# A change to a kernel

A Trainium2 kernel in raw Bass. Each change is traced through the code before it is run; then its result is given, and at the end why.

## The inputs

From the reference program:

~~~python
kernel_name = 'mk_rec_standalone_d1_rec_r8_f2e3e9'
_drawn_inputs = setup_inputs
def setup_inputs(seed: int=0):
    np.random.seed(seed)
    _w = jnp.asarray
    def _rec_inputs():
        import jax
        import jax.numpy as jnp
        _rk = jax.random.key(seed)
        r_sequence_ids = jax.random.randint(jax.random.fold_in(_rk, 1), (512, 200), 35, 109962, jnp.int32)
        return r_sequence_ids
    r_sequence_ids = _rec_inputs()
    def _L0_rec_setup():
        import jax, jax.numpy as jnp
        import numpy as np
        N_ITEMS = 12500
        HIDDEN = 512
        BATCH = 64
        SEQ = 200
        key = jax.random.key(seed)
        k1, k2, k3 = jax.random.split(key, 3)
        sequence_ids = jax.random.randint(k1, (BATCH, SEQ), 0, 13750, dtype=jnp.int64 if jax.config.jax_enable_x64 else jnp.int32)
        emb_table = jax.random.normal(k2, (N_ITEMS, HIDDEN), dtype=jnp.float32) * 0.02
        proj_w = jax.random.normal(k3, (HIDDEN, N_ITEMS), dtype=jnp.float32) * 0.02
        proj_b = jnp.zeros((N_ITEMS,), dtype=jnp.float32)
        return {'sequence_ids': sequence_ids, 'emb_table': emb_table, 'proj_w': proj_w, 'proj_b': proj_b}
    _L0_rec_all = _L0_rec_setup()
    _L0_rec_in = {k: v for k, v in _L0_rec_all.items() if k in ('emb_table', 'proj_w', 'proj_b')}
    del _L0_rec_all
    return {'r_sequence_ids': r_sequence_ids, 'L0_rec_emb_table': _L0_rec_in['emb_table'], 'L0_rec_proj_w': _L0_rec_in['proj_w'], 'L0_rec_proj_b': _L0_rec_in['proj_b']}
def setup_inputs(seed=0):
    import zlib
    import numpy as np
    out = dict(_drawn_inputs(seed))
    spreads = {'L0_rec_proj_b': (0.0, 0.1)}
    factors = {'L0_rec_emb_table': 2.919, 'L0_rec_proj_w': 2.915}
    for name, (base, spread) in spreads.items():
        noise = np.random.default_rng([zlib.crc32(name.encode()), seed]).standard_normal(out[name].shape)
        drawn = base * np.exp(spread * noise) if base else spread * noise
        out[name] = jnp.asarray(drawn.astype(out[name].dtype))
    for name, factor in factors.items():
        out[name] = (out[name] * factor).astype(out[name].dtype)
    return out
~~~

## The kernel

This version passes the check below. Parts that the changes do not touch are left out, as marked.

~~~python
from contextlib import ExitStack
import concourse.bass as bass
from concourse import mybir
ALU = mybir.AluOpType
ACT = mybir.ActivationFunctionType
AX = mybir.AxisListType
F32 = mybir.dt.float32
F32R = mybir.dt.float32r
I32 = mybir.dt.int32
U32 = mybir.dt.uint32
P = 128
PAIR = 2
SLOTS = 8
HALF = SLOTS // 2
LEFT, RIGHT, ALL = range(HALF), range(HALF, SLOTS), range(SLOTS)
RING = 5
LOW = 32
def build_program(nc, ids_dram, table_dram, weight_dram, bias_dram, out_dram):
    users, seq = ids_dram.shape
    items, hidden = table_dram.shape
    tiles = users // P
# ... lines 22 to 33 stand in the diff
        def ps(name, shape):
            return ctx.enter_context(nc.psum_tensor(name, shape, F32))
        def sem(name):
            return ctx.enter_context(nc.semaphore(name))
        ids = sb("ids", [P, tiles, seq], I32)
        keys = sb("keys", [P, tiles, seq], F32)
        top = sb("top", [P, tiles, SLOTS], F32)
        pick = sb("pick", [P, tiles, 2, SLOTS], I32)
        keep = sb("keep", [P, tiles, 2, SLOTS], F32)
        first = sb("first", [P, 2, SLOTS], F32)
        count = sb("count", [P, tiles], F32)
        denom = sb("denom", [P, tiles], F32)
        share = sb("share", [P, tiles], F32)
        most = sb("most", [1, tiles], F32)
        within = sb("within", [1, tiles], F32)
        most_up = sb("most_up", [1, tiles], I32)
# ... lines 50 to 59 stand in the diff
        w_hi = sb("w_hi", [P, RING, depth, chunk], F32R)
        w_lo = sb("w_lo", [P, RING, depth, chunk], F32R)
        out_sb = sb("out_sb", [P, RING, chunk], F32)
        bias_parts = sb("bias_parts", [P, steps, chunk], F32R)
        bias_flat = bias_parts[:, :, :].rearrange("p i n -> p (i n)")
# ... lines 65 to 73 stand in the diff
        out_ps = [ps(f"out_ps{b}", [P, chunk]) for b in range(RING)]
        user_ps = [ps(f"user_ps{t}", [P, depth, P]) for t in range(PAIR)]
        count_ps = ps("count_ps", [P, tiles * P])
        ids_landed = sem("ids_landed")
        bias_landed = sem("bias_landed")
        ramps_made = sem("ramps_made")
        keys_made = sem("keys_made")
        counted = sem("counted")
        count_steps = sem("count_steps")
        bias_cleared = sem("bias_cleared")
        pick_row_steps = sem("pick_row_steps")
        ident_made = sem("ident_made")
        bias_rounded = sem("bias_rounded")
        counts_turned = sem("counts_turned")
        rounds_ready = sem("rounds_ready")
        sorted_steps = [sem(f"sorted_steps{q}") for q in range(tiles)]
# ... lines 90 to 95 stand in the diff
        mean_turned = [sem(f"mean_turned{q}") for q in range(tiles)]
        user_hi_ready = [sem(f"user_hi_ready{q}") for q in range(tiles)]
        user_lo_ready = [sem(f"user_lo_ready{q}") for q in range(tiles)]
        w_landed = [sem(f"w_landed{j}") for j in range(RING)]
        w_hi_ready = [sem(f"w_hi_ready{j}") for j in range(RING)]
        w_lo_ready = [sem(f"w_lo_ready{j}") for j in range(RING)]
        out_summed = [sem(f"out_summed{b}") for b in range(RING)]
        out_copied = [sem(f"out_copied{b}") for b in range(RING)]
        out_stored = [sem(f"out_stored{b}") for b in range(RING)]
        bias_row_landed = sem("bias_row_landed")
        spreads_started = sem("spreads_started")
        bias_wide_ready = [sem(f"bias_wide_ready{j}") for j in range(RING)]
        w_view = weight_dram.rearrange("(k p) n -> p k n", p=P)
# ... lines 109 to 118 stand in the diff
            n = len(leg[0]) * j + t
            return n % RING, n // RING
        def place_first(leg, j, t):
            return j, t
        def uses(leg, i, before):
            return i * len(leg[0]) + (leg[1] + before)
        def columns(leg, i, j):
# ... lines 126 to 137 stand in the diff
        def _(sp):
# ... lines 139 to 149 stand in the diff
                sp.wait_ge(w_lo_ready[j], n)
                sp.dma_start(w_raw[:, j], w_view[:, :, columns(leg, i, j)]).then_inc(w_landed[j], 16)
            def load_bias(leg, i, m):
                if not (isinstance(m, int) and m == 0):
# ... lines 154 to 160 stand in the diff
            sp.wait_ge(mean_steps[tiles - 1], 1)
# ... lines 162 to 177 stand in the diff
                        rows[:, h, k, :], None, table_dram,
                        bass.IndirectOffsetOnAxis(pick[:, q, h, k:k + 1].bitcast(U32), 0),
                        bounds_check=items - 1, oob_is_err=False).then_inc(row_landed[q][h][k], 16)
# ... lines 181 to 211 stand in the diff
                pool.wait_ge(bias_row_landed, m * 16 + 16)
                for j in range(RING):
                    if last_leg is None:
                        pool.wait_ge(mean_steps[tiles - 1], 1)
                    else:
                        width = len(last_leg[0])
                        b, before = place(last_leg, j, width - 1)
                        pool.wait_ge(out_copied[b], uses(last_leg, last, before + 2 - width))
                    pool.sem_inc(spreads_started, 1)
                    pool.partition_broadcast(bias_wide[:, j, :], bias_row[:, j * chunk:(j + 1) * chunk]
                                             ).then_inc(bias_wide_ready[j], 1)
            def rest(q):
# ... lines 224 to 228 left out
                with pool.If(n_doubles[q] > 0):
# ... lines 230 to 233 left out
                    pool.wait_ge(rows_added[q], n_doubles[q] * (2 * SLOTS) + late_rounds * SLOTS)
                    pool.sem_inc(gathers_started, 1)
# ... lines 236 to 240 left out
            pool.wait_ge(rows_added[2], (late_rounds - 1) * SLOTS)
            start_round(3, half(3, 0), 0)
            gather(3, half(3, 0), ALL)
            pool.wait_ge(rows_added[2], n_halves[2] * HALF)
            pool.sem_inc(gathers_started, 1)
            start_round(3, half(3, 1), 0)
            gather(3, half(3, 1), ALL)
            for r in range(2, late_rounds - 1):
                start_round(3, half(3, r), r // 2)
                gather(3, half(3, r), ALL)
            rest(3)
# ... lines 252 to 260 stand in the diff
            pe.wait_ge(ident_made, 1)
            for q in range(tiles):
# ... lines 263 to 268 stand in the diff
                    mm = pe.transpose(user_ps[q % PAIR][:, k, :], acc[:, q % PAIR, 0, k * P:(k + 1) * P], ident[:, :])
                mm.then_inc(mean_turned[q], 1)
            def user_parts_ready(q):
                pe.wait_ge(user_hi_ready[q], 1)
                pe.wait_ge(user_lo_ready[q], 1)
            def project(leg, i, j, t, b, before):
# ... lines 275 to 277 left out
                pe.wait_ge(out_copied[b], uses(leg, i, before) + 1)
# ... lines 279 to 281 left out
                for k in range(depth):
                    hi, lo = user_hi[:, q, k, :], user_lo[:, q, k, :]
                    pe.matmul(out_ps[b][:, :], hi, w_hi[:, j, k, :], start=(not forth and k == 0), stop=False)
                    pe.matmul(out_ps[b][:, :], hi, w_lo[:, j, k, :], start=False, stop=False)
                    mm = pe.matmul(out_ps[b][:, :], lo, w_hi[:, j, k, :], start=False, stop=(k == depth - 1))
                mm.then_inc(out_summed[b], 1)
            def project_step(leg, i, turn=None):
                for j in range(RING):
                    if turn is not None and j == RING - 1:
# ... lines 291 to 317 stand in the diff
                act.sem_inc(out_copied[b], 1)
                act.sem_inc(out_stored[b], 16)
            def take_high(leg, i, j, where=place):
                if leg is None:
                    act.wait_ge(w_landed[j], 16)
                else:
                    act.wait_ge(w_landed[j], (i + (leg[2] + 1)) * 16 + 16)
                    b, before = where(leg, j, len(leg[0]) - 1)
                    act.wait_ge(out_summed[b], uses(leg, i, before) + 1)
                act.activation(w_hi[:, j], w_raw[:, j], ACT.Copy).then_inc(w_hi_ready[j], 1)
            def user_high(q):
                act.wait_ge(mean_turned[q], 1)
                act.activation(user_hi[:, q], user_ps[q % PAIR][:, :, :], ACT.Copy).then_inc(user_hi_ready[q], 1)
            def copy_out(leg, i, b, before):
                act.wait_ge(out_summed[b], uses(leg, i, before) + 1)
                act.wait_ge(out_stored[b], uses(leg, i, before) * 16 + 16)
                act.activation(out_sb[:, b, :], out_ps[b][:, :], ACT.Copy).then_inc(out_copied[b], 1)
            def store(leg, i, j, t, b, before):
                act.wait_ge(out_copied[b], uses(leg, i, before) + 2)
                q = leg[0][t]
                act.dma_start(out_dram[q * P:(q + 1) * P, columns(leg, i, j)], out_sb[:, b, :]
                              ).then_inc(out_stored[b], 16)
            def forth_step(leg, i, turned=None):
                width = len(leg[0])
                for j in range(RING):
# ... lines 343 to 349 stand in the diff
                        store(leg, i, j, t, *place(leg, j, t))
            def back_step(leg, i, more=True):
                for j in range(RING):
                    if more:
                        take_high(leg, i, j)
                    for t in range(len(leg[0])):
                        store(leg, i, j, t, *place(leg, j, t))
            act.wait_ge(bias_cleared, 1)
            act.wait_ge(bias_landed, 32)
            for lo in (0, LOW):
                act.activation(bias_parts[lo:lo + RING], bias_raw[lo:lo + RING], ACT.Copy).then_inc(bias_rounded, 1)
            for j in range(RING):
# ... lines 362 to 388 stand in the diff
        def _(dve):
            taken = [[0] for _ in range(tiles)]
            ROUND_STEPS = 3
            def step(q, ins):
                taken[q][0] += 1
                ins.then_inc(sorted_steps[q], 1)
            def settled(q, base=0):
                dve.wait_ge(sorted_steps[q], base + taken[q][0])
            def refill(q, h, base=0):
                dve.tensor_scalar(pick[:, q, h, :], top[:, q, :], -1.0, float(items), ALU.mult, ALU.add
                                  ).then_inc(picks_ready[q][h], 1)
                step(q, dve.match_replace(keys[:, q, :], top[:, q, :], keys[:, q, :], 0.0))
                settled(q, base)
                step(q, dve.tensor_scalar(keep[:, q, h, :], pick[:, q, h, :], float(items), None, ALU.is_lt))
                step(q, dve.max(top[:, q, :], keys[:, q, :]))
            def first_refill(q, h):
# ... lines 405 to 412 left out
                step(q, dve.max(top[:, q, :], keys[:, q, :]))
            def add_rows(q, h, used, r, slots, between={}):
                for k in slots:
                    row, weight, total = rows[:, h, k, :], keep[:, q, h, k:k + 1], acc[:, q % PAIR, k % 2, :]
                    dve.wait_ge(row_landed[q][h][k], 16 * used + 16)
                    if isinstance(r, int) and r == 0 and k < 2:
                        dve.tensor_scalar(total, row, weight, None, ALU.mult).then_inc(rows_added[q], 1)
                    else:
# ... lines 421 to 430 stand in the diff
            def add_round(q, h, used, r, between={}):
                if isinstance(r, int) and r == 0:
                    settled(q)
                add_rows(q, h, used, r, ALL, between)
                end_round(q, h, r)
            def take_low(n, j):
# ... lines 437 to 442 stand in the diff
                dve.wait_ge(mean_steps[q], 1)
                dve.tensor_scalar(total, total, share[:, q:q + 1], None, ALU.mult).then_inc(mean_steps[q], 1)
            def user_low(q):
                dve.wait_ge(user_hi_ready[q], 1)
                dve.tensor_tensor(user_lo[:, q], user_ps[q % PAIR][:, :, :], user_hi[:, q].bitcast(F32), ALU.subtract
# ... lines 448 to 453 left out
            step(0, dve.max(top[:, 0, :], keys[:, 0, :]))
            dve.wait_ge(keys_made, 2)
            dve.tensor_scalar(valid, keys[:, :, :], 0.0, None, ALU.is_gt).then_inc(counted, 1)
            first_refill(0, 0)
            first_refill(0, 1)
# ... lines 459 to 531 stand in the diff
            def half_round(q, r, part):
                add_rows(q, half(q, r), r // 2, r, (LEFT, RIGHT)[part])
                if part == 1:
                    end_round(q, half(q, r), r)
            def rest(q):
                last = late_rounds - 1
                add_rows(q, half(q, last), last // 2, last, LEFT)
                with dve.If(n_halves[q] > 2 * last + 1):
                    add_rows(q, half(q, last), last // 2, last, RIGHT)
                    end_round(q, half(q, last), last)
                with dve.If(n_doubles[q] > 0):
                    with dve.Fori(0, n_doubles[q]) as d:
                        for r in (late_rounds, late_rounds + 1):
                            add_round(q, half(q, r), d + r // 2, d * 2 + r)
                dve.wait_ge(rows_added[q], last * SLOTS + HALF)
# ... lines 547 to 575 stand in the diff
            mean(3)
            user_low(3)
            def add_bias(leg, i, m, j, b, before):
                dve.wait_ge(bias_wide_ready[j], m + 1)
                dve.wait_ge(out_stored[b], uses(leg, i, before) * 16 + 16)
                dve.wait_ge(out_summed[b], uses(leg, i, before) + 1)
                dve.tensor_tensor(out_sb[:, b, :], out_ps[b][:, :], bias_wide[:, j, :], ALU.add
                                  ).then_inc(out_copied[b], 1)
            def back_step(leg, i, m, more=True):
                for j in range(RING):
                    for t in range(len(leg[0])):
                        add_bias(leg, i, m, j, *place(leg, j, t))
                    if more:
# ... lines 589 to 597 stand in the diff
    from concourse.bass_utils import run_bass_kernel_spmd
    given = {"ids": r_sequence_ids, "table": L0_rec_emb_table, "weight": L0_rec_proj_w, "bias": L0_rec_proj_b}
    arrays = {f"{name}_dram": np.ascontiguousarray(a) for name, a in given.items()}
    nc = bacc.Bacc("TRN2", target_bir_lowering=False, num_devices=1)
    args = [nc.dram_tensor(name, a.shape, mybir.dt.from_np(a.dtype), kind="ExternalInput").ap()
            for name, a in arrays.items()]
# ... lines 604 to 608 left out
~~~

## The check

Each version is built for the chip and then run in the instruction-level simulator with its race detector on. The run must end, and the outputs must be finite and agree with the reference within bounds. A version can fail by a data race, a semaphore race, a deadlock, NaN or inf, wrong values, a read of memory that it has not written, or a refusal by the build. The simulator fills memory that was never written with NaN and refuses most reads of bytes that still belong to an earlier tile. The race detector takes semaphore waits and drains, with what follows from them, as order. Queue order serves between TensorE's matmuls and transposes, except in the row-tile case below; on another engine it does not order a compute instruction's write after an earlier compute instruction's read, whatever the distance. It also counts as data races, when nothing orders them, two engines on one PSUM bank and 32-partition quadrant, reads included; two matmuls from different row tiles of one tiling mode into one bank and quadrant; and two Pool instructions in which different Q7 cores both read or both write the same 16 partitions, the cores being counted from each operand's start partition. A wait on an engine's compute instruction covers its earlier compute instructions. Most reads of SBUF or PSUM bytes last written under another tensor's name are refused, padding included.

## Change 1, to the kernel above

~~~diff
--- before.py
+++ after.py
@@ -22,12 +22,12 @@
     depth = hidden // P
     chunk = items // (RING * RING)
     steps = items // (chunk * RING)
-    early = 3
-    late = steps - early
-    assert chunk * RING * steps == items and chunk <= 512 and chunk % 2 == 0 and tiles == 4 and steps == 5
-    first_rounds = 2
+    late = 2
+    middle = steps - 2 - late
+    assert chunk * RING * steps == items and chunk <= 512 and chunk % 2 == 0 and tiles == 4 and middle == 1
+    first_rounds = (3, 2)
     late_rounds = 5
-    assert max(first_rounds + 1, late_rounds) * SLOTS <= seq
+    assert max(first_rounds[0] + 1, late_rounds) * SLOTS <= seq
     with ExitStack() as ctx:
         def sb(name, shape, dt):
             return ctx.enter_context(nc.sbuf_tensor(name, shape, dt))
@@ -50,10 +50,10 @@
         halves = sb("halves", [1, tiles], I32)
         loops_up = sb("loops_up", [1, tiles], I32)
         loops = sb("loops", [1, tiles], I32)
-        left_added = sb("left_added", [1, 1], I32)
         valid = ids[:, :, :].bitcast(F32)
         rows = sb("rows", [P, 2, SLOTS, hidden], F32)
         acc = sb("acc", [P, PAIR, 2, hidden], F32)
+        diagonals = acc[:, 1, :, :].rearrange("p a n -> p (a n)").rearrange("p (k m) -> p k m", m=P)
         user_hi = sb("user_hi", [P, tiles, depth, P], F32R)
         user_lo = sb("user_lo", [P, tiles, depth, P], F32R)
         w_raw = sb("w_raw", [P, RING, depth, chunk], F32)
@@ -65,9 +65,11 @@
         bias_raw = out_sb[:, :, :]
         pick_row = sb("pick_row", [P, RING, P], F32R)
         ident = sb("ident", [P, P], F32)
-        ramp = acc[:, 0, :, :].rearrange("p a n -> p (a n)")[:, 0:RING * P].bitcast(I32)
-        pick_low = acc[:, 1, :, :].rearrange("p a n -> p (a n)")[:, 0:RING * P]
-        ramp_sq = acc[:, 1, :, :].rearrange("p a n -> p (a n)")[:, RING * P:RING * P + P].bitcast(I32)
+        share_diagonal = sb("share_diagonal", [P, P], F32)
+        room = w_raw[:, RING - 1, :, :].rearrange("p k n -> p (k n)")
+        ramp = room[:, 0:RING * P].bitcast(I32)
+        pick_low = room[:, RING * P:2 * RING * P]
+        ramp_sq = room[:, 2 * RING * P:(2 * RING + 1) * P].bitcast(I32)
         bias_wide = rows[:, 0, :, :].rearrange("p k n -> p (k n)")[:, 0:RING * chunk].rearrange(
             "p (j n) -> p j n", n=chunk)
         bias_row = rows[0:1, 1, :, :].rearrange("p k n -> p (k n)")[:, 0:RING * chunk]
@@ -90,6 +92,10 @@
         picks_ready = [[sem(f"picks_ready{q}_{h}") for h in range(2)] for q in range(tiles)]
         row_landed = [[[sem(f"row_landed{q}_{h}_{k}") for k in range(SLOTS)] for h in range(2)]
                       for q in range(tiles)]
+        acc_cleared = sem("acc_cleared")
+        diagonals_ready = sem("diagonals_ready")
+        share_diagonal_ready = sem("share_diagonal_ready")
+        rows_summed = sem("rows_summed")
         gathers_started = sem("gathers_started")
         rows_added = [sem(f"rows_added{q}") for q in range(tiles)]
         mean_steps = [sem(f"mean_steps{q}") for q in range(tiles)]
@@ -109,10 +115,13 @@
         bias_view = bias_dram.rearrange("(i j n) -> j i n", j=RING, n=chunk)
         bias_line = bias_dram.rearrange("(o n) -> o n", o=1)
         block = ctx.enter_context(nc.Block())
-        FORTH_EARLY = ((0, 1), 0, 0, 0, 1)
-        FORTH_LATE = ((0, 1, 2), 2 * early, early, early, 1)
-        BACK_LATE = ((3,), 2 * early + 3 * late, steps - 1, steps - 1, -1)
-        BACK_EARLY = ((2, 3), 2 * early + 4 * late, steps - 1 + late, early - 1, -1)
+        FIRST = ((0,), 0, 0, 0, 1)
+        SECOND = ((0, 1), 1, 1, 1, 1)
+        MIDDLE = ((0, 1), 3, 2, 2, 1)
+        LATE = ((0, 1, 2), 3 + 2 * middle, 2 + middle, 2 + middle, 1)
+        BACK_LATE = ((3,), 3 + 2 * middle + 3 * late, steps - 1, steps - 1, -1)
+        BACK_MIDDLE = ((2, 3), 3 + 2 * middle + 4 * late, steps - 1 + late, steps - 1 - late, -1)
+        BACK_FIRST = ((1, 2, 3), 5 + 4 * middle + 4 * late, 2 * steps - 2, 0, -1)
         all_uses = 4 * steps
         loads = steps - 1 + steps
         def place(leg, j, t):
@@ -126,12 +135,12 @@
             return bass.ds(i * (leg[4] * RING * chunk) + (leg[3] * RING + j) * chunk, chunk)
         def half(q, r):
             return (r + (q == 3)) % 2
-        least_halves = (2 * first_rounds + 1,) * PAIR + (2 * late_rounds - 1,) * (tiles - PAIR)
+        least_halves = tuple(2 * n + 1 for n in first_rounds) + (2 * late_rounds - 1,) * (tiles - PAIR)
         def load_counts(engine):
             n_halves = [engine.value_load(halves[0:1, q:q + 1], min_val=least_halves[q],
                                           max_val=seq // HALF if q < PAIR else 2 * late_rounds)
                         for q in range(tiles)]
-            n_doubles = [engine.value_load(loops[0:1, q:q + 1], min_val=2 if q < PAIR else 0,
+            n_doubles = [engine.value_load(loops[0:1, q:q + 1], min_val=(1, 2, 0, 0)[q],
                                            max_val=(seq // SLOTS + 1) // 2) for q in range(tiles)]
             return n_halves, n_doubles
         @block.sync
@@ -139,11 +148,14 @@
             sp.dma_start(ids[:, :, :], ids_dram.rearrange("(t p) s -> p t s", p=P)).then_inc(ids_landed, 16)
             sp.dma_start(bias_raw[0:RING], bias_view).then_inc(bias_landed, 16)
             sp.dma_start(bias_raw[LOW:LOW + RING], bias_view).then_inc(bias_landed, 16)
-            after = ((0, 0, 0, 1), (0, 1, 0, 1), (0, 0, 0, 2), (0, 0, 3, 2), (1, 0, 0, 1))
+            after = ((0, 0, 0, 1), (0, 1, 0, 1), (0, 0, 0, 2), (0, 0, 6, 2), (1, 0, 0, 1))
             for j in range(RING):
                 q, h, k, used = after[j]
                 sp.wait_ge(row_landed[q][h][k], 16 * used)
-                sp.dma_start(w_raw[:, j], w_view[:, :, columns(FORTH_EARLY, 0, j)]).then_inc(w_landed[j], 16)
+                if j == RING - 1:
+                    sp.wait_ge(ident_made, 1)
+                    sp.wait_ge(pick_row_steps, 2)
+                sp.dma_start(w_raw[:, j], w_view[:, :, columns(FIRST, 0, j)]).then_inc(w_landed[j], 16)
             def load(leg, i, j):
                 n = i + leg[2]
                 sp.wait_ge(w_hi_ready[j], n)
@@ -154,7 +166,7 @@
                     sp.wait_ge(bias_wide_ready[RING - 1], m)
                 at = columns(leg, i, 0)
                 sp.dma_start(bias_row, bias_line[:, bass.ds(at.start, RING * chunk)]).then_inc(bias_row_landed, 16)
-            for leg, first_step, end in ((FORTH_EARLY, 1, early), (FORTH_LATE, 0, late), (BACK_LATE, 1, late)):
+            for leg, first_step, end in ((SECOND, 0, 1 + middle), (LATE, 0, late), (BACK_LATE, 1, late)):
                 with sp.Fori(first_step, end) as i:
                     for j in range(RING):
                         load(leg, i, j)
@@ -162,16 +174,16 @@
             load_bias(BACK_LATE, 0, 0)
             with sp.Fori(1, late) as i:
                 load_bias(BACK_LATE, i, i)
-            with sp.Fori(0, early) as i:
-                load_bias(BACK_EARLY, i, i + late)
-                for j in range(RING):
-                    load(BACK_EARLY, i, j)
+            with sp.Fori(0, 2 + middle) as i:
+                load_bias(BACK_MIDDLE, i, i + late)
+                for j in range(RING):
+                    load(BACK_MIDDLE, i, j)
         @block.gpsimd
         def _(pool):
-            pool.memset(bias_parts[:, :, :].bitcast(F32), 0.0).then_inc(bias_cleared, 1)
             pool.iota(ramp_sq, [[-1, P]], base=0, channel_multiplier=1).then_inc(ramps_made, 1)
             pool.iota(ramp.rearrange("p (j m) -> p j m", m=P), [[-1, RING], [0, P]], base=0,
                       channel_multiplier=1).then_inc(ramps_made, 1)
+            pool.memset(bias_parts[:, :, :].bitcast(F32), 0.0).then_inc(bias_cleared, 1)
             def gather(q, h, slots):
                 for k in slots:
                     pool.indirect_dma_start(
@@ -181,31 +193,41 @@
             def start_round(q, h, used):
                 pool.wait_ge(picks_ready[q][h], used + 1)
                 pool.sem_inc(gathers_started, 1)
-            for q in range(PAIR):
-                for h in range(first_rounds):
-                    start_round(q, h, 0)
-                    if q == 1 and h == 0:
-                        pool.wait_ge(rows_added[0], pool.value_load(left_added[:, :], min_val=SLOTS, max_val=seq))
-                        pool.sem_inc(gathers_started, 1)
-                        gather(q, h, LEFT)
-                        pool.wait_ge(rows_added[0], n_halves[0] * HALF)
-                        pool.sem_inc(gathers_started, 1)
-                        gather(q, h, RIGHT)
-                    else:
-                        gather(q, h, ALL)
-                if q == 0:
-                    pool.wait_ge(rounds_ready, 3)
-                    n_halves, n_doubles = load_counts(pool)
-                with pool.Fori(1, n_doubles[q]) as d:
-                    start_round(q, 0, d)
-                    gather(q, 0, LEFT)
-                    with pool.If(n_halves[q] > d * 4 + 1):
-                        gather(q, 0, RIGHT)
-                        with pool.If(n_halves[q] > d * 4 + 2):
-                            start_round(q, 1, d)
-                            gather(q, 1, LEFT)
-                            with pool.If(n_halves[q] > d * 4 + 3):
-                                gather(q, 1, RIGHT)
+            for r in range(first_rounds[0]):
+                start_round(0, r % 2, r // 2)
+                gather(0, r % 2, ALL)
+            pool.wait_ge(rounds_ready, 2)
+            n_halves, n_doubles = load_counts(pool)
+            with pool.Fori(0, n_doubles[0]) as d:
+                start_round(0, 1, d + 1)
+                gather(0, 1, LEFT)
+                with pool.If(n_halves[0] > d * 4 + 7):
+                    gather(0, 1, RIGHT)
+                    with pool.If(n_halves[0] > d * 4 + 8):
+                        start_round(0, 0, d + 2)
+                        gather(0, 0, LEFT)
+                        with pool.If(n_halves[0] > d * 4 + 9):
+                            gather(0, 0, RIGHT)
+            pool.wait_ge(rows_summed, first_rounds[0] * SLOTS)
+            with pool.If(n_halves[0] > 2 * (first_rounds[0] + 1)):
+                pool.wait_ge(rows_added[0], n_halves[0] * HALF)
+                pool.sem_inc(gathers_started, 1)
+            start_round(1, 0, 0)
+            gather(1, 0, ALL)
+            pool.wait_ge(rows_added[0], n_halves[0] * HALF)
+            pool.sem_inc(gathers_started, 1)
+            start_round(1, 1, 0)
+            gather(1, 1, ALL)
+            with pool.Fori(1, n_doubles[1]) as d:
+                start_round(1, 0, d)
+                gather(1, 0, LEFT)
+                with pool.If(n_halves[1] > d * 4 + 1):
+                    gather(1, 0, RIGHT)
+                    with pool.If(n_halves[1] > d * 4 + 2):
+                        start_round(1, 1, d)
+                        gather(1, 1, LEFT)
+                        with pool.If(n_halves[1] > d * 4 + 3):
+                            gather(1, 1, RIGHT)
             pool.wait_ge(rows_added[1], n_halves[1] * HALF)
             pool.sem_inc(gathers_started, 1)
             def spread_bias(leg, i, m, last_leg, last):
@@ -252,9 +274,9 @@
             spread_bias(BACK_LATE, 0, 0, None, None)
             with pool.Fori(1, late) as i:
                 spread_bias(BACK_LATE, i, i, BACK_LATE, i)
-            spread_bias(BACK_EARLY, 0, late, BACK_LATE, late)
-            with pool.Fori(1, early) as i:
-                spread_bias(BACK_EARLY, i, i + late, BACK_EARLY, i)
+            spread_bias(BACK_MIDDLE, 0, late, BACK_LATE, late)
+            with pool.Fori(1, 2 + middle) as i:
+                spread_bias(BACK_MIDDLE, i, i + late, BACK_MIDDLE, i)
         @block.tensor
         def _(pe):
             pe.wait_ge(counted, 2)
@@ -263,6 +285,20 @@
                 mm = pe.matmul(count_ps[0:1, q * P:(q + 1) * P], count[:, q:q + 1], ident[:, :],
                                start=True, stop=True)
             mm.then_inc(counts_turned, 1)
+            for r in range(first_rounds[0]):
+                for n in ALL:
+                    pe.wait_ge(row_landed[0][r % 2][n], 16 * (r // 2) + 16)
+                    pe.wait_ge(diagonals_ready, r * SLOTS + n + 1)
+                    for k in range(depth):
+                        mm = pe.matmul(user_ps[0][:, k, :], rows[:, r % 2, n, k * P:(k + 1) * P], diagonals[:, n, :],
+                                       start=(r == 0 and n == 0 and k == 0), stop=False)
+                    mm.then_inc(rows_summed, 1)
+            pe.wait_ge(share_diagonal_ready, 1)
+            pe.wait_ge(mean_steps[0], 1)
+            for k in range(depth):
+                mm = pe.matmul(user_ps[0][:, k, :], acc[:, 0, 0, k * P:(k + 1) * P], share_diagonal[:, :],
+                               start=False, stop=(k == depth - 1))
+            mm.then_inc(mean_turned[0], 1)
             def turn_mean(q):
                 pe.wait_ge(mean_steps[q], 2)
                 for k in range(depth):
@@ -291,27 +327,26 @@
                         turn_mean(turn)
                     for t in range(len(leg[0])):
                         project(leg, i, j, t, *place(leg, j, t))
-            turn_mean(0)
             pe.wait_ge(bias_rounded, 3)
             pe.wait_ge(pick_row_steps, 2)
-            for t in range(PAIR):
-                if t > 0:
-                    turn_mean(t)
-                user_parts_ready(t)
-                for j in range(RING):
-                    project(FORTH_EARLY, 0, j, t, *place_first(FORTH_EARLY, j, t))
-            with pe.Fori(1, early - 1) as i:
-                project_step(FORTH_EARLY, i)
-            project_step(FORTH_EARLY, early - 1, turn=2)
+            user_parts_ready(0)
+            for leg, t in ((FIRST, 0), (SECOND, 0), (SECOND, 1)):
+                if t == 1:
+                    turn_mean(1)
+                    user_parts_ready(1)
+                for j in range(RING):
+                    project(leg, 0, j, t, *place_first(leg, j, t))
+            project_step(MIDDLE, 0, turn=2)
             user_parts_ready(2)
             with pe.Fori(0, late - 1) as i:
-                project_step(FORTH_LATE, i)
-            project_step(FORTH_LATE, late - 1, turn=3)
+                project_step(LATE, i)
+            project_step(LATE, late - 1, turn=3)
             user_parts_ready(3)
             with pe.Fori(0, late) as i:
                 project_step(BACK_LATE, i)
-            with pe.Fori(0, early) as i:
-                project_step(BACK_EARLY, i)
+            with pe.Fori(0, 1 + middle) as i:
+                project_step(BACK_MIDDLE, i)
+            project_step(BACK_FIRST, 0)
         @block.scalar
         def _(act):
             for b in range(RING):
@@ -343,7 +378,7 @@
                     if turned is not None and j == RING - 1:
                         user_high(turned)
                     for t in range(width):
-                        if t == width - 1 and not (leg is FORTH_LATE and turned is not None):
+                        if t == width - 1 and not (leg is LATE and turned is not None):
                             take_high(leg, i, j)
                         copy_out(leg, i, *place(leg, j, t))
                     for t in range(width):
@@ -362,27 +397,25 @@
                 take_high(None, 0, j)
             act.wait_ge(bias_rounded, 3)
             user_high(0)
-            for t in range(PAIR):
-                if t > 0:
-                    user_high(t)
-                for j in range(RING):
-                    if t == PAIR - 1:
-                        take_high(FORTH_EARLY, 0, j, place_first)
-                    copy_out(FORTH_EARLY, 0, *place_first(FORTH_EARLY, j, t))
+            for leg, t in ((FIRST, 0), (SECOND, 0), (SECOND, 1)):
+                if t == 1:
+                    user_high(1)
+                for j in range(RING):
+                    if t == len(leg[0]) - 1:
+                        take_high(leg, 0, j, place_first)
+                    copy_out(leg, 0, *place_first(leg, j, t))
                     if j > 0:
-                        store(FORTH_EARLY, 0, j - 1, t, *place_first(FORTH_EARLY, j - 1, t))
-                store(FORTH_EARLY, 0, RING - 1, t, *place_first(FORTH_EARLY, RING - 1, t))
-            with act.Fori(1, early - 1) as i:
-                forth_step(FORTH_EARLY, i)
-            forth_step(FORTH_EARLY, early - 1, turned=2)
+                        store(leg, 0, j - 1, t, *place_first(leg, j - 1, t))
+                store(leg, 0, RING - 1, t, *place_first(leg, RING - 1, t))
+            forth_step(MIDDLE, 0, turned=2)
             with act.Fori(0, late - 1) as i:
-                forth_step(FORTH_LATE, i)
-            forth_step(FORTH_LATE, late - 1, turned=3)
+                forth_step(LATE, i)
+            forth_step(LATE, late - 1, turned=3)
             with act.Fori(0, late) as i:
                 back_step(BACK_LATE, i)
-            with act.Fori(0, early - 1) as i:
-                back_step(BACK_EARLY, i)
-            back_step(BACK_EARLY, early - 1, more=False)
+            with act.Fori(0, 1 + middle) as i:
+                back_step(BACK_MIDDLE, i)
+            back_step(BACK_FIRST, 0, more=False)
             for b in range(RING):
                 act.wait_ge(out_stored[b], 16 * all_uses + 16)
         @block.vector
@@ -421,10 +454,10 @@
                         dve.wait_ge(rows_added[q], SLOTS * r + k - 1)
                         dve.scalar_tensor_tensor(out=total, in0=row, scalar=weight, in1=total,
                                                  op0=ALU.mult, op1=ALU.add).then_inc(rows_added[q], 1)
-                    for j in between.get(k, ()):
-                        take_low(0, j)
-            def end_round(q, h, r):
-                dve.wait_ge(rows_added[q], SLOTS * r + SLOTS)
+                    for n, j in between.get(k, ()):
+                        take_low(n, j)
+            def end_round(q, h, r, used=None):
+                dve.wait_ge(used or rows_added[q], SLOTS * r + SLOTS)
                 settled(q, r * ROUND_STEPS)
                 refill(q, h, r * ROUND_STEPS)
                 taken[q][0] -= ROUND_STEPS
@@ -437,6 +470,13 @@
                 dve.wait_ge(w_hi_ready[j], n + 1)
                 dve.tensor_tensor(w_lo[:, j], w_raw[:, j], w_hi[:, j].bitcast(F32), ALU.subtract
                                   ).then_inc(w_lo_ready[j], 1)
+            def make_diagonals(r):
+                settled(0, max(r - 1, 0) * ROUND_STEPS)
+                for k in ALL:
+                    if r > 0:
+                        dve.wait_ge(rows_summed, SLOTS * (r - 1) + k + 1)
+                    dve.tensor_scalar(diagonals[:, k, :], ident[:, :], keep[:, 0, r % 2, k:k + 1], share[:, 0:1],
+                                      ALU.mult, ALU.mult).then_inc(diagonals_ready, 1)
             def mean(q):
                 total = acc[:, q % PAIR, 0, :]
                 dve.tensor_tensor(total, total, acc[:, q % PAIR, 1, :], ALU.add).then_inc(mean_steps[q], 1)
@@ -459,73 +499,94 @@
             dve.tensor_reduce(count[:, :], valid, AX.X, ALU.add).then_inc(counted, 1)
             dve.wait_ge(ramps_made, 2)
             dve.tensor_scalar(ident[:, :], ramp_sq, 0.0, None, ALU.is_equal).then_inc(ident_made, 1)
+            dve.wait_ge(counted, 2)
+            dve.tensor_scalar(denom[:, :], count[:, :], 1.0, None, ALU.max).then_inc(count_steps, 1)
             dve.tensor_scalar(pick_low, ramp, float(LOW), None, ALU.is_equal).then_inc(pick_row_steps, 1)
-            for q in (1, 2):
-                step(q, dve.max(top[:, q, :], keys[:, q, :]))
+            dve.wait_ge(count_steps, 1)
+            dve.reciprocal(share[:, :], denom[:, :]).then_inc(count_steps, 1)
+            dve.memset(acc[:, 0, :, :], 0.0).then_inc(acc_cleared, 1)
+            dve.wait_ge(count_steps, 2)
+            dve.wait_ge(ident_made, 1)
+            make_diagonals(0)
             dve.wait_ge(pick_row_steps, 1)
             dve.scalar_tensor_tensor(out=pick_row[:, :, :].rearrange("p j m -> p (j m)"), in0=ramp, scalar=0.0,
                                      in1=pick_low, op0=ALU.is_equal, op1=ALU.add).then_inc(pick_row_steps, 1)
-            for r in range(2):
-                for q in (1, 2):
-                    settled(q)
-                    refill(q, half(q, r))
-            dve.wait_ge(counted, 2)
-            dve.tensor_scalar(denom[:, :], count[:, :], 1.0, None, ALU.max).then_inc(count_steps, 1)
-            dve.wait_ge(count_steps, 1)
-            dve.reciprocal(share[:, :], denom[:, :]).then_inc(count_steps, 1)
+            dve.tensor_scalar(share_diagonal[:, :], ident[:, :], share[:, 0:1], None, ALU.mult
+                              ).then_inc(share_diagonal_ready, 1)
             dve.wait_ge(counts_turned, 1)
             dve.tensor_reduce(most[:, :], count_ps[0:1, :].rearrange("o (q u) -> o q u", q=tiles), AX.X, ALU.max
                               ).then_inc(count_steps, 1)
             dve.wait_ge(count_steps, 3)
-            pair, others = slice(0, PAIR), slice(PAIR, tiles)
-            pair_least, least = ((least_halves[q] - 1) * HALF + 1.0 for q in (0, PAIR))
+            others = slice(PAIR, tiles)
+            least = [(n - 1) * HALF + 1.0 for n in least_halves]
             whole = float(late_rounds * SLOTS)
-            dve.tensor_scalar(within[:, pair], most[:, pair], pair_least, None, ALU.max).then_inc(count_steps, 1)
-            dve.tensor_scalar(within[:, others], most[:, others], least, whole, ALU.max, ALU.min
+            for q in range(PAIR):
+                dve.tensor_scalar(within[:, q:q + 1], most[:, q:q + 1], least[q], None, ALU.max).then_inc(count_steps, 1)
+            dve.tensor_scalar(within[:, others], most[:, others], least[PAIR], whole, ALU.max, ALU.min
                               ).then_inc(count_steps, 1)
             dve.tensor_scalar(loops_up[:, others], most[:, others], whole, 2 * SLOTS - 1 - whole, ALU.max, ALU.add
                               ).then_inc(count_steps, 1)
-            dve.wait_ge(count_steps, 5)
+            dve.wait_ge(count_steps, 7)
             dve.tensor_scalar(most_up[:, :], within[:, :], HALF - 1.0, None, ALU.add).then_inc(count_steps, 1)
-            dve.tensor_scalar(loops_up[:, pair], within[:, pair], 2 * SLOTS - 1.0, None, ALU.add
-                              ).then_inc(count_steps, 1)
-            dve.wait_ge(count_steps, 8)
+            for q, before in ((0, first_rounds[0] * SLOTS), (1, 0)):
+                dve.tensor_scalar(loops_up[:, q:q + 1], within[:, q:q + 1], 2 * SLOTS - 1.0 - before, None, ALU.add
+                                  ).then_inc(count_steps, 1)
+            dve.wait_ge(count_steps, 10)
             for to, up, part in ((halves, most_up, HALF), (loops, loops_up, 2 * SLOTS)):
                 dve.tensor_scalar(to[:, :], up[:, :], part.bit_length() - 1, None, ALU.logical_shift_right
                                   ).then_inc(rounds_ready, 1)
-            dve.wait_ge(rounds_ready, 2)
-            dve.tensor_scalar(left_added[:, :], loops[:, 0:1], 2.0 * SLOTS, float(HALF - 2 * SLOTS), ALU.mult, ALU.add
-                              ).then_inc(rounds_ready, 1)
-            dve.wait_ge(pick_row_steps, 2)
-            add_round(0, 0, 0, 0)
+            make_diagonals(1)
+            end_round(0, 0, 0, rows_summed)
+            step(1, dve.max(top[:, 1, :], keys[:, 1, :]))
+            for r in range(2):
+                settled(1)
+                refill(1, r)
             dve.wait_ge(bias_rounded, 2)
             low = slice(LOW, LOW + RING)
             dve.tensor_tensor(bias_parts[low], bias_raw[low], bias_parts[low].bitcast(F32), ALU.subtract
                               ).then_inc(bias_rounded, 1)
-            dve.wait_ge(rounds_ready, 3)
+            take_low(0, 0)
+            make_diagonals(2)
+            end_round(0, 1, 1, rows_summed)
+            dve.wait_ge(rounds_ready, 2)
             n_halves, n_doubles = load_counts(dve)
-            add_round(0, 1, 0, 1, {3: [0]})
-            def add_doubles(q):
-                with dve.Fori(1, n_doubles[q]) as d:
-                    add_rows(q, 0, d, d * 2, LEFT)
-                    with dve.If(n_halves[q] > d * 4 + 1):
-                        add_rows(q, 0, d, d * 2, RIGHT)
-                        end_round(q, 0, d * 2)
-                        with dve.If(n_halves[q] > d * 4 + 2):
-                            add_rows(q, 1, d, d * 2 + 1, LEFT)
-                            with dve.If(n_halves[q] > d * 4 + 3):
-                                add_rows(q, 1, d, d * 2 + 1, RIGHT)
-                                end_round(q, 1, d * 2 + 1)
-            add_doubles(0)
+            take_low(0, 1)
+            take_low(0, 2)
+            end_round(0, 0, 2, rows_summed)
+            dve.sem_inc(rows_added[0], first_rounds[0] * SLOTS)
+            dve.wait_ge(acc_cleared, 1)
+            with dve.Fori(0, n_doubles[0]) as d:
+                add_rows(0, 1, d + 1, d * 2 + 3, LEFT)
+                with dve.If(n_halves[0] > d * 4 + 7):
+                    add_rows(0, 1, d + 1, d * 2 + 3, RIGHT)
+                    end_round(0, 1, d * 2 + 3)
+                    with dve.If(n_halves[0] > d * 4 + 8):
+                        add_rows(0, 0, d + 2, d * 2 + 4, LEFT)
+                        with dve.If(n_halves[0] > d * 4 + 9):
+                            add_rows(0, 0, d + 2, d * 2 + 4, RIGHT)
+                            end_round(0, 0, d * 2 + 4)
             dve.wait_ge(rows_added[0], n_halves[0] * HALF)
-            mean(0)
+            dve.tensor_tensor(acc[:, 0, 0, :], acc[:, 0, 0, :], acc[:, 0, 1, :], ALU.add).then_inc(mean_steps[0], 1)
             settled(1)
             add_rows(1, 0, 0, 0, range(0, 3))
             user_low(0)
-            add_rows(1, 0, 0, 0, range(3, SLOTS), {4: [1], 7: [2]})
+            add_rows(1, 0, 0, 0, range(3, SLOTS), {3: [(0, 3)], 5: [(0, 4)], 7: [(1, 0)]})
             end_round(1, 0, 0)
-            add_round(1, 1, 0, 1, {2: [3], 6: [4]})
-            add_doubles(1)
+            add_round(1, 1, 0, 1, {1: [(1, 1)], 3: [(1, 2)], 5: [(1, 3)], 7: [(1, 4)]})
+            with dve.Fori(1, n_doubles[1]) as d:
+                add_rows(1, 0, d, d * 2, LEFT)
+                with dve.If(n_halves[1] > d * 4 + 1):
+                    add_rows(1, 0, d, d * 2, RIGHT)
+                    end_round(1, 0, d * 2)
+                    with dve.If(n_halves[1] > d * 4 + 2):
+                        add_rows(1, 1, d, d * 2 + 1, LEFT)
+                        with dve.If(n_halves[1] > d * 4 + 3):
+                            add_rows(1, 1, d, d * 2 + 1, RIGHT)
+                            end_round(1, 1, d * 2 + 1)
+            step(2, dve.max(top[:, 2, :], keys[:, 2, :]))
+            for r in range(2):
+                settled(2)
+                refill(2, half(2, r))
             dve.wait_ge(rows_added[1], n_halves[1] * HALF)
             mean(1)
             user_low(1)
@@ -547,29 +608,22 @@
             for j in range(RING):
                 if j < RING - 1:
                     half_round(2, j // 2, j % 2)
-                take_low(1, j)
+                take_low(2, j)
             step(3, dve.max(top[:, 3, :], keys[:, 3, :]))
             for r in range(2):
                 settled(3)
                 refill(3, half(3, r))
-            for j in range(RING):
-                if j < RING - 1:
-                    half_round(2, 2 + j // 2, j % 2)
-                take_low(2, j)
+            for j in range(RING - 1):
+                half_round(2, 2 + j // 2, j % 2)
+                take_low(3, j)
             rest(2)
             mean(2)
-            take_low(3, 0)
-            take_low(3, 1)
-            half_round(3, 0, 0)
-            take_low(3, 2)
-            half_round(3, 0, 1)
-            take_low(3, 3)
             user_low(2)
-            take_low(3, 4)
+            take_low(3, RING - 1)
             for j in range(RING):
-                if j < RING - 1:
-                    half_round(3, 1 + j // 2, j % 2)
+                half_round(3, j // 2, j % 2)
                 take_low(4, j)
+            half_round(3, 2, 1)
             half_round(3, 3, 0)
             half_round(3, 3, 1)
             rest(3)
@@ -589,9 +643,9 @@
                         take_low(i + (leg[2] + 1), j)
             with dve.Fori(0, late) as i:
                 back_step(BACK_LATE, i, i)
-            with dve.Fori(0, early - 1) as i:
-                back_step(BACK_EARLY, i, i + late)
-            back_step(BACK_EARLY, early - 1, steps - 1, more=False)
+            with dve.Fori(0, 1 + middle) as i:
+                back_step(BACK_MIDDLE, i, i + late)
+            back_step(BACK_FIRST, 0, steps - 1, more=False)
 def kernel(r_sequence_ids, L0_rec_emb_table, L0_rec_proj_w, L0_rec_proj_b):
     import numpy as np
     import concourse.bacc as bacc
~~~

### Trace

1. Inventory, in diff order.
 - Constants: `early=3` becomes steps 1/`middle`=1/`late`=2 with a first step; `first_rounds=(3,2)`.
 - Buffers: `left_added` goes. `diagonals` is a view of `acc[:,1]`, `share_diagonal` is new, and `ramp`, `pick_low`, `ramp_sq` move from `acc` to `w_raw[:,4]`.
 - Semaphores: `acc_cleared`, `diagonals_ready`, `share_diagonal_ready`, `rows_summed`.
 - Legs: FIRST, SECOND, MIDDLE, LATE, BACK_LATE, BACK_MIDDLE, BACK_FIRST; `least_halves` and loop minima change.
 - SP: `after[3]`, two waits before load 4, new loop bounds.
 - Pool: iotas before the memset; tile 0 gathers three fixed rounds, then doubles.
 - PE: tile 0's first three rounds are summed in `user_ps[0]`; leg calls change.
 - ACT: leg calls. DVE: diagonals, counters, tile 0 tail, `take_low` schedule, back legs.

2. Shapes. chunk=12500/25=500, depth=4, steps=5. `room` has 2000 elements and 11*128=1408 are used. `diagonals` is 2*512=1024=8*128. PSUM is 5+2+1=8 banks. Semaphores stay near 150.

3. SBUF in bytes per partition: ids+keys 6400; rows 32768; acc 8192; user_hi+user_lo 16384; w_raw, w_hi, w_lo 120000; out_sb+bias_parts 20000; pick_row 2560; ident 512; share_diagonal 512; top, pick, keep, first 704. The sum is 208032, plus small count tensors. The limit is about 208 KiB, about 212,800, which leaves about 4.8 KB. The remaining [P,4] and [1,4] tensors are 16 bytes each before padding, so it fits.

4. Ramps in `w_raw[:,4]`. Could load 4 overwrite them early? SP waits `ident_made` 1 and `pick_row_steps` 2. The latter is the last reader of `ramp` and `pick_low`; the former is the reader of `ramp_sq`. DVE waits `ramps_made` 2 first. All are views of one tensor name.

5. Diagonals. `make_diagonals(0)` follows waits for `count_steps` 2, `ident_made` 1 and `settled(0)`. Both pointer scalars are fp32. For r=1, slot k waits `rows_summed` >= k+1; for r=2, 8+k+1. PE increments after the fourth matmul of each slot, so each overwrite follows its read. For r=2 the base is 3, which covers the refill that `end_round(0,0,0)` made.

6. Does refill overwrite `keep` while DVE still reads it? `end_round(...,rows_summed)` waits 8, 16, 24; PE reached these only after the matching `diagonals_ready`. The same wait protects `rows` and `pick`: the gather of round 2 needs `picks_ready[0][0]` >= 2, issued after `rows_summed` 8.

7. PSUM group. `start` holds only at r=n=k=0. The Trainium skill's PSUM page says such a matmul clears the bits of the whole 2 KiB bank in its quadrants, so k=1..3 overwrite at n=0 and accumulate later. M=128 covers all quadrants. The result is out[m,n]=rows[n,m]*keep*share, the transposed share of the mean. The last four matmuls add `acc[:,0,0]` times `share_diagonal`, so the share is applied once everywhere.

8. Might an unwritten row bring NaN through the contraction? Rounds 0 and 1 take `first_refill` picks, whose body is left out; the old code multiplied the same rows by `keep`, which would also have given NaN. Round 2 goes to half 0, written at round 0, so a skipped index leaves finite data.

9. Tile 0 tail. `acc[:,0]` is zeroed and `acc_cleared` awaited. `sem_inc(rows_added[0],24)` supports the waits: d=0, k=0 asks 23, k=1 asks 24, k=2 asks 25. `row_landed` for round 3 is 16*1+16=32 (second use of half 1); round 4 asks 48 (third use of half 0). Pool asks `picks_ready[0][1]` >= 2 and `[0][0]` >= 3, both reached. The `keep` of round 3 is settled by `settled(0,6)`, that of round 4 by `settled(0,9)`.

10. Counts. `count_steps`: denom 1, share 2, most 3, within 6, loops_up 7, wait 7; then 10, wait 10. Within 25 gives 28>>2=7 halves and (25-9)>>4=1 double. Within 41 gives 11 halves and 2 doubles. Tile 1 at 17 gives 5 and 2. The minima (7,5,9,9) and (1,2,0,0) match. The printed waits on `rounds_ready` are now 2.

11. Handover to tile 1. `gather(1,0)` overwrites half 0: `rows_summed` 24 covers PE, and halves above 8 add the `rows_added[0]` wait. `gather(1,1)` always waits for all adds. DVE writes `acc[:,1]` after `rows_summed` 24, so the diagonals are dead. Tile 2 reuses `acc[:,0]` after `user_low(0)`, whose wait chain runs through `mean_turned[0]`.

12. Uses per bank: FIRST 0, SECOND 1, MIDDLE 3, LATE 5, BACK_LATE 11, BACK_MIDDLE 13, BACK_FIRST 17, end 20=`all_uses`. Steps forth cover tile 0; 0,1; 0,1; 0,1,2; 0,1,2. Steps back from 4 cover 3; 3; 2,3; 2,3; 1,2,3. Every block is written once. Load indices are 0; 1,2; 3,4; 5; 6,7,8, and SP issues exactly these.

13. Deadlock, early. Loads 0 to 2 depend on rounds 0,1,2 of tile 0. The `take_low(0,2)` call needs round 2, whose picks came from the earlier `end_round(0,0,0)`. Load 4 needs `row_landed[1][0][0]`; tile 1 picks are made before. `user_low(0)` waits for ACT, which first takes load 4: that gather needs no DVE work after it. `take_low(1,0)` needs FIRST j=0, with `user_lo(0)` and `w_lo` in place; (1,4) needs `take_low(0,4)`, done at k=5.

14. Deadlock, middle. PE turns tile 2 before MIDDLE j=4. DVE reaches `mean(2)` after `take_low(3,0..3)`, which needs only MIDDLE j<4. `take_low(3,4)` stands after `user_low(2)`. `take_low(4,j)` needs LATE 0, whose inputs are ready. Tile 3 turns at LATE 1 j=4, after all of `take_low(4,*)`.

15. Tile 3 half rounds are (0,0)…(2,0), then (2,1),(3,0),(3,1), `rest`: complete. In the back legs, the bias spread for i=2 waits on BACK_MIDDLE step 1; m runs 0..4. `take_low` gives 7, 8 in BACK_MIDDLE and none in BACK_FIRST.

16. The definition of `forth` in `project` is left out; its text is unchanged and cannot name the renamed legs.

17. Weighing. No fault was found. The riskiest new access is PE reading `diagonals` in `acc[:,1]` while DVE rewrites it and later starts tile 1 there; `dve.wait_ge(rows_summed, SLOTS * (r - 1) + k + 1)` and the wait for 24 in `end_round` close it. A pass is forecast, with some risk in unseen lines.

Verdict before the run: it passes the check (chance of passing: 82 in 100).

### Result

The version passed the check.

## Why change 1 passed

A near version deadlocked:

~~~text
DeadlockException: Deadlock detected!
simulate(): machine quiescent with 15 timeline(s) still parked — deadlock:
  Core 0: DVE waits for ACT, ACT waits for PE, PE waits for DVE.
  The program has branches, so an instruction said to be still to come may never run.
  Core 0: DVE is stuck at I-3986 (TensorTensor, kernel.py:471): w_hi_ready4 (Sem222) is 3 and must be >= 4. ACT I-2838 (Activation, kernel.py:362) would add 1, but comes 4 instructions after I-2832, where ACT is stuck; 3 more instructions would add to it.
[cut]
~~~

From that version to this one:

~~~diff
--- before.py
+++ after.py
@@ -614,11 +614,11 @@
                 settled(3)
                 refill(3, half(3, r))
-            for j in range(RING):
-                if j < RING - 1:
-                    half_round(2, 2 + j // 2, j % 2)
+            for j in range(RING - 1):
+                half_round(2, 2 + j // 2, j % 2)
                 take_low(3, j)
             rest(2)
             mean(2)
             user_low(2)
+            take_low(3, RING - 1)
             for j in range(RING):
                 half_round(3, j // 2, j % 2)
~~~

The easiest place to break was the handover of tile 2. At `j == RING - 1` of `forth_step(MIDDLE, 0, turned=2)`, ACT runs `user_high(2)` before `take_high(leg, i, 4)`. `user_high(2)` waits for `mean_turned[2]`. PE gives that only in `turn_mean(2)`, behind `pe.wait_ge(mean_steps[q], 2)`, and DVE raises `mean_steps[2]` in `mean(2)`.

DVE must therefore reach `mean(2)` without the high part of weight load 3 in slot 4. The loop `for j in range(RING - 1)` stops at `take_low(3, 3)`, and `take_low(3, RING - 1)` stands after `mean(2)` and `user_low(2)`.

The near version ran `take_low(3, 4)` inside the loop, before `rest(2)` and `mean(2)`. Its message fits: `w_hi_ready4` is 3 (loads 0, 1, 2) and must be 4, which is the `n + 1` of `take_low` at n=3. The ACT activation that would add 1 comes after the instruction where ACT is stuck, likely `user_high(2)`; PE likely stands at `turn_mean(2)`. The deciding rule comes from the code: each engine's program runs in order, so a wait placed ahead of the increment it indirectly needs closes a cycle. The message confirms the three engines.

On a chip. No chip run of this version is shown, and a pass in the simulator leaves that open.

The trace in hindsight. Step 14 decided it: it puts PE's turn of tile 2 before MIDDLE j=4, finds that `take_low(3,0..3)` "needs only MIDDLE j<4", and notes that `take_low(3,4)` stands after `user_low(2)`. That is exactly the order the near version lacked, though the step does not spell out that ACT's `user_high(2)` precedes its `take_high`.

The recounts hold: 208032 bytes, 150 semaphores, `count_steps` 7 and 10, uses 0, 1, 3, 5, 11, 13, 17, 20. 

Step 8 (the `first_refill` body) and step 16 (the definition of `forth`) rested on left-out lines; the pass settles both for the simulator and these inputs. Step 17 named the diagonals as riskiest, while the near run points to the tile 2 handover.

To carry over. When a change reshuffles split work between engines around a turning step, follow each moved wait to its producer and check what that producer's engine must pass first; here, the wait on the high part of load 3 in the last slot may not precede the mean which that engine awaits.
